# Software-pipelining changes in both layers: layer-0 norm and product order, and layer-1 sign/split granularity, bank evacuation and value refill order

A Trainium2 kernel in raw Bass, reviewed for correctness before it was run.

## The reference

~~~python
import numpy as np
import jax
import jax.numpy as jnp
def _softmax(x, axis=-1):
    return jax.nn.softmax(x, axis=axis)
def _gelu(x):
    return jax.nn.gelu(x, approximate=True)
def _silu(x):
    return jax.nn.silu(x)
def _sigmoid(x):
    return jax.nn.sigmoid(x)
def _layernorm(x, axis=-1, eps=1e-05):
    m = jnp.mean(x, axis=axis, keepdims=True)
    v = jnp.var(x, axis=axis, keepdims=True)
    return (x - m) / jnp.sqrt(v + eps)
def _scatter_add(tgt, idx, src, axis=0):
    return tgt.at[idx].add(src)
def _segment_sum(src, seg, n):
    return jax.ops.segment_sum(src, seg, n)
kernel_name = 'mk_adj_preln_d2_adj_r2_72ab54'
def setup_inputs(seed: int=0):
    np.random.seed(seed)
    _w = jnp.asarray
    def _rec_inputs():
        import jax
        import jax.numpy as jnp
        _gk = jax.random.key(seed)
        x = -0.0002928 + 1 * jax.random.normal(jax.random.fold_in(_gk, 1), (4096, 256), jnp.float32)
        _a = jax.random.bernoulli(jax.random.fold_in(_gk, 2), 0.00195312, (4096, 4096))
        adj = _a.astype(jnp.int32)
        return (x, adj)
    x, adj = _rec_inputs()
    def _L0_gnn_setup():
        import jax, jax.numpy as jnp
        import numpy as np
        N, D_IN, D_OUT = (4096, 256, 256)
        key = jax.random.key(seed)
        ks = jax.random.split(key, 8)
        scale_in = 1.0 / np.sqrt(D_IN)
        scale_cat = 1.0 / np.sqrt(2 * D_OUT)
        return {'x': jax.random.normal(ks[0], (N, D_IN), dtype=jnp.float32), 'adj': jax.random.randint(ks[1], (N, N), 0, 2, dtype=jnp.int32), 'W_self': jax.random.uniform(ks[2], (D_IN, D_OUT), jnp.float32, -scale_in, scale_in), 'b_self': jax.random.uniform(ks[3], (D_OUT,), jnp.float32, -scale_in, scale_in), 'W_nb': jax.random.uniform(ks[4], (D_IN, D_OUT), jnp.float32, -scale_in, scale_in), 'b_nb': jax.random.uniform(ks[5], (D_OUT,), jnp.float32, -scale_in, scale_in), 'W_comb': jax.random.uniform(ks[6], (2 * D_OUT, D_OUT), jnp.float32, -scale_cat, scale_cat), 'b_comb': jax.random.uniform(ks[7], (D_OUT,), jnp.float32, -scale_cat, scale_cat)}
    _L0_gnn_all = _L0_gnn_setup()
    _L0_gnn_in = {k: v for k, v in _L0_gnn_all.items() if k in ('W_self', 'b_self', 'W_nb', 'b_nb', 'W_comb', 'b_comb')}
    del _L0_gnn_all
    def _L1_gnn_setup():
        import jax, jax.numpy as jnp
        import numpy as np
        NEG_SLOPE = 0.2
        N, IN_DIM, OUT_DIM, N_HEADS = (2048, 256, 256, 4)
        D_K = OUT_DIM // N_HEADS
        key = jax.random.key(seed)
        k1, k2, k3, k4, k5 = jax.random.split(key, 5)
        H = jax.random.normal(k1, (N, IN_DIM), dtype=jnp.float32)
        A = jax.random.randint(k2, (N, N), 0, 2, dtype=jnp.int32)
        W = jax.random.normal(k3, (IN_DIM, OUT_DIM), dtype=jnp.float32) * (1.0 / np.sqrt(IN_DIM))
        a_l = jax.random.normal(k4, (N_HEADS, D_K), dtype=jnp.float32) * 0.1
        a_r = jax.random.normal(k5, (N_HEADS, D_K), dtype=jnp.float32) * 0.1
        return {'H': H, 'A': A, 'W': W, 'a_l': a_l, 'a_r': a_r}
    _L1_gnn_all = _L1_gnn_setup()
    _L1_gnn_in = {k: v for k, v in _L1_gnn_all.items() if k in ('W', 'a_l', 'a_r')}
    del _L1_gnn_all
    return {'x': x, 'adj': adj, 'L0_gnn_W_self': _L0_gnn_in['W_self'], 'L0_gnn_b_self': _L0_gnn_in['b_self'], 'L0_gnn_W_nb': _L0_gnn_in['W_nb'], 'L0_gnn_b_nb': _L0_gnn_in['b_nb'], 'L0_gnn_W_comb': _L0_gnn_in['W_comb'], 'L0_gnn_b_comb': _L0_gnn_in['b_comb'], 'L1_gnn_W': _L1_gnn_in['W'], 'L1_gnn_a_l': _L1_gnn_in['a_l'], 'L1_gnn_a_r': _L1_gnn_in['a_r']}
def reference(x, adj, L0_gnn_W_self, L0_gnn_b_self, L0_gnn_W_nb, L0_gnn_b_nb, L0_gnn_W_comb, L0_gnn_b_comb, L1_gnn_W, L1_gnn_a_l, L1_gnn_a_r):
    import jax
    import jax.numpy as jnp
    def _L0_gnn_ref(x, adj, W_self, b_self, W_nb, b_nb, W_comb, b_comb):
        import jax, jax.numpy as jnp
        import numpy as np
        N, D_IN, D_OUT = (4096, 256, 256)
        mask = (adj > 0).astype(x.dtype)
        deg = jnp.sum(mask, axis=1, keepdims=True)
        agg = mask @ x / jnp.maximum(deg, 1.0)
        self_f = x @ W_self + b_self
        nb_f = agg @ W_nb + b_nb
        combined = jnp.concatenate([self_f, nb_f], axis=-1)
        out = combined @ W_comb + b_comb
        return jax.nn.relu(out)
    def _L1_gnn_ref(H, A, W, a_l, a_r):
        import jax, jax.numpy as jnp
        import numpy as np
        NEG_SLOPE = 0.2
        N, IN_DIM, OUT_DIM, N_HEADS = (2048, 256, 256, 4)
        D_K = OUT_DIM // N_HEADS
        n = H.shape[0]
        mask = A + jnp.eye(n, dtype=A.dtype) > 0
        Wh = (H @ W).reshape(n, N_HEADS, D_K)
        sl = jnp.einsum('nhd,hd->nh', Wh, a_l)
        sr = jnp.einsum('nhd,hd->nh', Wh, a_r)
        e = jax.nn.leaky_relu(sl[:, :, None] + sr.T[None, :, :], negative_slope=NEG_SLOPE)
        e = jnp.where(mask[:, None, :], e, -jnp.inf)
        alpha = jnp.nan_to_num(jax.nn.softmax(e, axis=2), nan=0.0)
        out = jnp.einsum('nhm,mhd->nhd', alpha, Wh).reshape(n, OUT_DIM)
        return jax.nn.elu(out)
    h = jnp.maximum(_layernorm(x, axis=-1), 0.0)
    x = x + _L0_gnn_ref(h, adj, L0_gnn_W_self, L0_gnn_b_self, L0_gnn_W_nb, L0_gnn_b_nb, L0_gnn_W_comb, L0_gnn_b_comb)
    h = jnp.maximum(_layernorm(x, axis=-1), 0.0)
    x = x + _L1_gnn_ref(h, adj, L1_gnn_W, L1_gnn_a_l, L1_gnn_a_r)
    return x
_drawn_inputs = setup_inputs
def setup_inputs(seed=0):
    import zlib
    import numpy as np
    out = dict(_drawn_inputs(seed))
    spreads = {}
    factors = {'L0_gnn_b_self': 5.646, 'L0_gnn_b_nb': 5.091, 'L0_gnn_b_comb': 3.1, 'L1_gnn_a_l': 3.606}
    for name, (base, spread) in spreads.items():
        noise = np.random.default_rng([zlib.crc32(name.encode()), seed]).standard_normal(out[name].shape)
        drawn = base * np.exp(spread * noise) if base else spread * noise
        out[name] = jnp.asarray(drawn.astype(out[name].dtype))
    for name, factor in factors.items():
        out[name] = (out[name] * factor).astype(out[name].dtype)
    return out
~~~

## The kernel before

This version passed the check below.

Parts that the change does not touch are left out, as marked.

~~~python
from contextlib import ExitStack
import concourse.bass as bass
from concourse import mybir
F32 = mybir.dt.float32
F16 = mybir.dt.float16
BF16 = mybir.dt.bfloat16
F8 = mybir.dt.float8e4
I32 = mybir.dt.int32
I8 = mybir.dt.int8
U8 = mybir.dt.uint8
U16 = mybir.dt.uint16
ALU = mybir.AluOpType
ACT = mybir.ActivationFunctionType
AX_X = mybir.AxisListType.X
P = 128
N = 4096
D = 256
H = 4
DK = D // H
NK = N // (2 * P)
NT = 2 * NK
ONE = 0x38
WSCALE = 256.0
GSCALE = 16.0
VSCALE = 256.0
EPS = 1e-5
SLOPE = 0.2
DV = DK + 1
STRIP = 1024
NS = N // STRIP
NJ = STRIP // P
NG = H * NS
VBLK = 2 * DV
CH = 4
NCH = NK // CH
NQ = NK // 2
VSTEPS = 6
def build(nc, x, adj, W_self, b_self, W_nb, b_nb, W_comb, b_comb, W, a_l, a_r, out):
    own_d = nc.dram_tensor("own_scratch", (NK, P, 2 * D), F32, kind="Internal").ap()
    x1_d = nc.dram_tensor("x1_scratch", (NT, P, D), F32, kind="Internal").ap()
    wh_d = nc.dram_tensor("wh_scratch", (NT, P, D), F32, kind="Internal").ap()
    s_d = nc.dram_tensor("s_scratch", (NG, STRIP), F32, kind="Internal").ap()
    with ExitStack() as ctx:
        mask = ctx.enter_context(nc.sbuf_tensor("mask", [P, NK, N], U16))
        sr = ctx.enter_context(nc.sbuf_tensor("sr", [P, NT, 2 * H], F32))
        diag = ctx.enter_context(nc.sbuf_tensor("diag", [P, 2 * P], U16))
        ident = ctx.enter_context(nc.sbuf_tensor("ident", [P, P], F32))
# ... lines 48 to 51 left out
def layer0(nc, x, adj, W_self, b_self, W_nb, b_nb, W_comb, b_comb, W, a_l, a_r,
# ... lines 53 to 55 left out
    HALF = N // 2
    HK = NK // 2
    NP2 = NK // 2
    E1 = D + 2 * H
    with ExitStack() as ctx:
        def sb(name, shape, dt):
            return ctx.enter_context(nc.sbuf_tensor(name, shape, dt))
        def psum(name, shape, dt):
            return ctx.enter_context(nc.psum_tensor(name, shape, dt))
        def sem(name):
            return ctx.enter_context(nc.semaphore(name))
# ... lines 67 to 272 left out
        def _(pe):
            pe.wait_ge(weights_in, 16 * 9)
            pe.wait_ge(consts, 4)
            for i in range(2):
                for c in range(2):
                    for q in range(2):
                        last = nc.tensor.transpose(ps_t32[i][:, (q * 2 + c) * P:(q * 2 + c + 1) * P],
                                                   w_in[i][:, c, q * P:(q + 1) * P], ident[:, :])
                last.then_inc(wT_ready, 1)
            for c in range(2):
                for i in range(2):
                    if c == 0:
                        pe.wait_ge(wT_copied, i + 1)
                    for q in range(2):
                        last = nc.tensor.matmul(ps_mm[c][:, i * D:(i + 1) * D],
                                                wT[i][:, q, c * P:(c + 1) * P], wc[:, 2 * i + q, :],
                                                start=(i == 0 and q == 0), stop=(q == 1),
                                                skip_group_check=True)
                last.then_inc(wmm_ready, 1)
            pe.wait_ge(bwide_ready, 1)
            for q in range(4):
                last = nc.tensor.matmul(ps_t32[0][:, 0:D], bwide[:, q, :], wc[:, q, :],
                                        start=(q == 0), stop=(q == 3))
            last.then_inc(wmm_ready, 1)
            def transposes(k, b):
                pe.wait_ge(h_ready, k + 1)
                pe.wait_ge(hT_copied, k + 1)
                for q in range(4):
                    last = nc.tensor.transpose(ps_hT[b][:, q * P:(q + 1) * P],
                                               h[:, b, q * P:(q + 1) * P], ident[:, :])
                last.then_inc(hT_ready, 1)
            def products(k, b):
                pe.wait_ge(hT_copied, k + 3)
                pe.wait_ge(mm_free, 2 * k + 2)
                for e in range(2):
                    for c in range(2):
                        for hp, wp in ((0, 0), (0, 1), (1, 0)):
                            last = nc.tensor.matmul(ps_mm[2 * b + e][:, :],
                                                    hT[hp][:, b, (2 * e + c) * P:(2 * e + c + 1) * P],
                                                    ab[wp][:, c, :], start=(c == 0 and hp + wp == 0),
                                                    stop=(c == 1 and hp == 1))
                    last.then_inc(mm_ready, 1)
            transposes(0, 0)
            transposes(1, 1)
            pe.wait_ge(ab_ready, 3)
            with pe.Fori(0, NP2 - 1) as i:
                for b in range(2):
                    products(i * 2 + b, b)
                    transposes(i * 2 + (b + 2), b)
            products(NK - 2, 0)
            products(NK - 1, 1)
            def words(t, e):
                for f in range(2):
                    pe.wait_ge(bits_ready, t * 2 + (f + 1))
                    if not isinstance(t, int) or t >= 1:
                        pe.wait_ge(words_copied, t * 2 + (f - 1))
                    w = bits[:, f, :].bitcast(BF16)
                    for q in range(HK):
                        last = nc.tensor.transpose(ps_t[f][:, q * P:(q + 1) * P], w[:, q * P:(q + 1) * P],
                                                   identb[:, :])
                    last.then_inc(words_ready, 1)
            def sums(t, e, f):
                if f == 0:
                    pe.wait_ge(words_copied, t * 2 + 2)
                    if not isinstance(t, int) or t >= 2:
                        pe.wait_ge(x1_ready, t - 1)
                    hold(pe, waits_passed)
                m = mT[:, e, :].bitcast(F8).rearrange("p (k n b) -> p k b n", k=NK, b=2)
                for kk in range(f * HK, (f + 1) * HK):
                    for b in range(2):
                        last = nc.tensor.matmul(ps_a[e][:, :], m[:, kk, b, :], g[:, 2 * kk + b, :],
                                                start=(kk == 0 and b == 0), stop=(kk == NK - 1 and b == 1))
                if f == 1:
                    last.then_inc(agg_ready, 1)
            def turn_h1(t, e):
                pe.wait_ge(h1_ready, t + 1)
                if not isinstance(t, int) or t >= 1:
                    pe.wait_ge(h1T_copied, t)
                for c in range(2):
                    last = nc.tensor.transpose(ps_h[:, c * P:(c + 1) * P], h1[:, e, c * P:(c + 1) * P], ident[:, :])
                last.then_inc(h1T_ready, 1)
            def wh_product(t, e):
# ... lines 355 to 357 left out
                for c in range(2):
                    for hp, wp in ((0, 0), (0, 1), (1, 0)):
                        last = nc.tensor.matmul(ps_w[:, 0:E1], h1T[:, e, hp, c * P:(c + 1) * P],
                                                wext[:, wp, c, :], start=(c == 0 and hp + wp == 0),
                                                stop=(c == 1 and hp == 1))
                last.then_inc(wh_mm_ready, 1)
            def tile(t, e, first=False, final=False):
                sums(t, e, 0)
                if not final:
                    words(t + 1, 1 - e)
                if not first:
                    turn_h1(t - 1, 1 - e)
                sums(t, e, 1)
                if not first:
                    wh_product(t - 1, 1 - e)
            pe.wait_ge(consts, 6)
            words(0, 0)
            pe.wait_ge(mm_free, 2 * NK + 4)
            tile(0, 0, first=True)
            tile(1, 1)
            with pe.Fori(1, NK - 1) as k:
                for e in range(2):
                    tile(k * 2 + e, e)
            tile(NT - 2, 0)
            tile(NT - 1, 1, final=True)
            turn_h1(NT - 1, 1)
            wh_product(NT - 1, 1)
        @block.scalar
        def _(act):
            act.wait_ge(consts, 4)
            def norm(k, b):
                act.wait_ge(var_ready, k + 1)
                nc.scalar.activation(std, mv[:, :, 1], ACT.Sqrt, bias=eps[:, 0:1]).then_inc(std_ready, 1)
                act.wait_ge(norm_ready, k + 1)
                if not isinstance(k, int) or k >= 2:
                    act.wait_ge(hT_ready, k - 1)
                for e in range(2):
                    last = nc.scalar.activation(h[:, b, e * D:(e + 1) * D], xin[:, b, e * D:(e + 1) * D], ACT.Relu,
                                                bias=shift[:, e:e + 1], scale=rstd[:, e:e + 1])
                last.then_inc(h_ready, 1)
            def high_hT(k, b):
                act.wait_ge(hT_ready, k + 1)
                nc.scalar.activation(hT[0][:, b, :], ps_hT[b][:, :], ACT.Copy).then_inc(hT_high, 1)
            def highs(k, b):
                for e in range(2):
                    act.wait_ge(mm_ready, k * 2 + (e + 1))
                    nc.scalar.activation(g[:, bass.ds(k * 2 + e, 1), 0:D], ps_mm[2 * b + e][:, D:2 * D].unsqueeze(1),
                                         ACT.Copy, scale=GSCALE / WSCALE).then_inc(high_ready, 1)
            norm(0, 0)
            for i in range(2):
                act.wait_ge(wT_ready, i + 1)
                nc.scalar.activation(wT[i].rearrange("p q d -> p (q d)"), ps_t32[i], ACT.Copy
                                     ).then_inc(wT_copied, 1)
            norm(1, 1)
            for c in range(2):
                act.wait_ge(wmm_ready, c + 1)
                nc.scalar.activation(ab[0][:, c, :], ps_mm[c][:, :], ACT.Copy, scale=WSCALE).then_inc(ab_high, 1)
            high_hT(0, 0)
            high_hT(1, 1)
            act.wait_ge(wa_step, 8)
            nc.scalar.activation(wext[:, 0, :, :], w_raw, ACT.Copy, scale=WSCALE).then_inc(ab_high, 1)
            with act.Fori(0, NP2 - 1) as i:
                for b in range(2):
                    norm(i * 2 + (b + 2), b)
                    highs(i * 2 + b, b)
                    high_hT(i * 2 + (b + 2), b)
            highs(NK - 2, 0)
            highs(NK - 1, 1)
            def degrees(t):
                for f in range(2):
                    if not isinstance(t, int) or t or f:
                        act.wait_ge(deg_ready, t * 2 + f)
                    act.wait_ge(bits_ready, t * 2 + (f + 1))
                    nc.scalar.activation(junk[:, :], bits[:, f, :], ACT.Copy,
                                         accum_out=degp[:, bass.ds(t, 1), f:f + 1].rearrange("p o f -> p (o f)")
                                         ).then_inc(deg_ready, 1)
            def norm1(t, e):
                act.wait_ge(var1_ready, t + 1)
                nc.scalar.activation(std1[:, :], mv1[:, 1:2], ACT.Sqrt, bias=eps[:, 0:1]).then_inc(std1_ready, 1)
                act.wait_ge(norm1_ready, t + 1)
                if not isinstance(t, int) or t >= 2:
                    act.wait_ge(h1T_ready, t - 1)
                nc.scalar.activation(h1[:, e, :], x1[:, e, :], ACT.Relu, bias=shift1[:, 0:1], scale=rstd1[:, 0:1]
# ... lines 441 to 444 left out
            def copy_wh(t, e, k):
                act.wait_ge(wh_mm_ready, t + 1)
                if not isinstance(k, int) or k:
                    act.wait_ge(wh_out[e], k * 16)
                nc.scalar.activation(wh[:, e, :], ps_w[:, 0:D], ACT.Copy, scale=VSCALE / WSCALE).then_inc(wh_ready, 1)
# ... lines 450 to 477 left out
            high_h1T(NT - 1, 1)
            copy_wh(NT - 1, 1, NK - 1)
        @block.vector
        def _(dve):
            dve.sem_inc(hT_copied, 2)
            dve.sem_inc(mm_free, 4)
            def norm(k, b, i):
                dve.wait_ge(x_in[b], (i + 1) * 16)
                for e in range(2):
                    last = nc.vector.bn_stats(stats[:, e, :], xin[:, b, e * D:(e + 1) * D])
                last.then_inc(dve_step, 1)
                dve.wait_ge(dve_step, k * 2 + 1)
                if not isinstance(k, int) or k:
                    dve.wait_ge(h_ready, k)
                hold(dve, waits_passed)
                for e in range(2):
                    last = nc.vector.bn_aggr(mv[:, e, :], stats[:, e, :])
                last.then_inc(var_ready, 1)
                dve.wait_ge(std_ready, k + 1)
                nc.vector.reciprocal(rstd, std).then_inc(dve_step, 1)
                dve.wait_ge(dve_step, k * 2 + 2)
                nc.vector.scalar_tensor_tensor(shift, mv[:, :, 0], -1.0, rstd, ALU.mult, ALU.mult
                                               ).then_inc(norm_ready, 1)
            def low_hT(k, b):
                dve.wait_ge(hT_high, k + 1)
                nc.vector.tensor_tensor(hT[1][:, b, :], ps_hT[b][:, :], hT[0][:, b, :], ALU.subtract
                                        ).then_inc(hT_copied, 1)
            def outputs(k, b, i):
                if not isinstance(i, int) or i:
                    dve.wait_ge(own_out[b], i * 16)
                for e in range(2):
                    bank = ps_mm[2 * b + e]
                    dve.wait_ge(high_ready, k * 2 + (e + 1))
                    nc.vector.scalar_tensor_tensor(ownA[:, b, e * D:(e + 1) * D], bank[:, 0:D], 1.0 / WSCALE,
                                                   cbias, ALU.mult, ALU.add).then_inc(own_ready, 1)
                    nc.vector.scalar_tensor_tensor(g[:, bass.ds(k * 2 + e, 1), D:2 * D].rearrange("p o d -> p (o d)"),
                                                   bank[:, D:2 * D], GSCALE / WSCALE,
                                                   g[:, bass.ds(k * 2 + e, 1), 0:D].rearrange("p o d -> p (o d)"),
                                                   ALU.mult, ALU.subtract).then_inc(mm_free, 1)
            norm(0, 0, 0)
            norm(1, 1, 0)
            dve.wait_ge(weights_in, 16 * 9)
            nc.vector.tensor_copy(bwide, bcol.unsqueeze(2).to_broadcast([P, 4, P])).then_inc(bwide_ready, 1)
            n = 0
            for c in range(2):
                for i in range(2):
                    nc.vector.tensor_tensor(aprod, w_raw[:, c, 0:D], abc[:, i, :], ALU.mult).then_inc(wa_step, 1)
# ... lines 525 to 531 left out
            for c in range(2):
                dve.wait_ge(ab_high, c + 1)
                nc.vector.scalar_tensor_tensor(ab[1][:, c, :], ps_mm[c][:, :], WSCALE, ab[0][:, c, :],
                                               ALU.mult, ALU.subtract).then_inc(ab_ready, 1)
            dve.wait_ge(wmm_ready, 3)
            nc.vector.tensor_tensor(cbias, ps_t32[0][:, 0:D], bcomb, ALU.add).then_inc(ab_ready, 1)
            low_hT(0, 0)
            low_hT(1, 1)
            dve.wait_ge(ab_high, 3)
            nc.vector.scalar_tensor_tensor(wext[:, 1, :, :], w_raw, WSCALE, wext[:, 0, :, :],
                                           ALU.mult, ALU.subtract).then_inc(ab_ready, 1)
            dve.wait_ge(ab_ready, 4)
            def two_pairs(i):
                for b in range(2):
                    norm(i * 2 + (b + 2), b, i + 1)
                    outputs(i * 2 + b, b, i)
                    low_hT(i * 2 + (b + 2), b)
            two_pairs(0)
            with dve.Fori(1, NP2 - 1) as i:
                two_pairs(i)
            def to_bits(t):
                for f in range(2):
                    dve.wait_ge(stage_in[f], (t + 1) * 16)
                    if not (isinstance(t, int) and t == 0):
                        dve.wait_ge(words_ready, t * 2 + (f - 1))
                        dve.wait_ge(deg_ready, t * 2 + (f - 1))
                    nc.vector.tensor_scalar(bits[:, f, :], stage[:, f, :], 0.0, float(ONE), ALU.is_gt, ALU.mult
                                            ).then_inc(bits_ready, 1)
            def copy_words(t, e):
                for f in range(2):
                    dve.wait_ge(words_ready, t * 2 + (f + 1))
                    if not isinstance(t, int) or t >= 2:
                        if f == 0:
                            dve.wait_ge(agg_ready, t - 1)
# ... lines 566 to 568 left out
            def post(t, e, k):
                STEPS = 7
# ... lines 571 to 573 left out
                dve.wait_ge(deg_ready, t * 2 + 2)
                link(nc.vector.tensor_reduce(deg[:, 0:1], degp[:, bass.ds(t, 1), :], AX_X, ALU.add), 1)
                link(nc.vector.tensor_scalar(deg[:, 1:2], deg[:, 0:1], float(ONE), GSCALE / ONE, ALU.max, ALU.mult), 2)
                link(nc.vector.reciprocal(deg[:, 2:3], deg[:, 1:2]), 3)
# ... lines 578 to 581 left out
                link(nc.vector.scalar_tensor_tensor(part[:, :], ps_a[e][:, D:2 * D], deg[:, 2:3], part[:, :],
                                                    ALU.mult, ALU.add), 5)
                if not isinstance(t, int) or t >= 2:
                    dve.wait_ge(x1_out[e], k * 16)
                    dve.wait_ge(h1_ready, t - 1)
# ... lines 587 to 589 left out
                link(nc.vector.bn_stats(stats1[:, :], x1[:, e, :]), 6)
                if not isinstance(t, int) or t >= 1:
                    dve.wait_ge(h1_ready, t)
                hold(dve, waits_passed)
# ... lines 594 to 596 left out
                nc.vector.scalar_tensor_tensor(shift1[:, :], mv1[:, 0:1], -1.0, rstd1[:, :], ALU.mult, ALU.mult
                                               ).then_inc(norm1_ready, 1)
            def low_h1T(t, e):
                dve.wait_ge(h1T_high, t + 1)
                nc.vector.tensor_tensor(h1T[:, e, 1, :], ps_h[:, 0:D], h1T[:, e, 0, :], ALU.subtract
                                        ).then_inc(h1T_copied, 1)
            to_bits(0)
            outputs(NK - 2, 0, NP2 - 1)
            outputs(NK - 1, 1, NP2 - 1)
            copy_words(0, 0)
            to_bits(1)
            copy_words(1, 1)
            to_bits(2)
# ... lines 610 to 626 left out
def layer1(nc, x1_d, wh_d, s_d, mask32, sr, diag, ident, out):
# ... lines 628 to 630 left out
    WS = STRIP // 2
    ASIGN = NK + NK // 2
    with ExitStack() as ctx:
        def sb(name, shape, dt):
            return ctx.enter_context(nc.sbuf_tensor(name, shape, dt))
        def sem(name):
            return ctx.enter_context(nc.semaphore(name))
# ... lines 638 to 652 left out
        acc = [ctx.enter_context(nc.psum_tensor(f"acc{j}", [P, 512], F32)) for j in range(NJ)]
# ... lines 654 to 698 left out
        def _(sp):
            sp.wait_ge(s_row_ready, 1)
            sp.dma_start(s_d.rearrange("g (j p) -> (g j) p", p=P), s_row).then_inc(s_out, 16)
            sp.wait_ge(s_out, 16)
            def load_s(gr, slot):
                sp.dma_start(srow[:, bass.ds(slot, 1), :, :].rearrange("p a o n -> p (a o) n"),
                             s_d[bass.ds(gr, 1), :].partition_broadcast(P)).then_inc(s_in, 16)
            def load_x1(gr):
                sp.dma_start(x1s[:, :, :], x1_v[bass.ds(gr % NS, 1), bass.ds(gr // NS, 1)]
# ... lines 708 to 714 left out
            def next_s(gr):
                sp.wait_ge(act_signs, (gr + 1) * ASIGN)
                hold(sp, waits_passed)
                sp.wait_ge(dve_signs, (gr + 1) * (NT - ASIGN))
                sp.wait_ge(s_in, (gr + 2) * 16)
                load_s(gr + 2, gr % 2)
# ... lines 721 to 736 left out
        def _(pool):
            def load_wh(h):
                pool.dma_start(whx[:, :, 0:DK], wh_v[bass.ds(h, 1)].rearrange("o p t d -> p (o t) d")
                               ).then_inc(wh_in, 16)
            load_wh(0)
            pool.sem_inc(num_ready, 1)
            pool.sem_inc(val_step, VSTEPS)
            pool.wait_ge(rmax_ready, 1)
            nc.gpsimd.partition_all_reduce(rall, rmax, P, bass.bass_isa.ReduceOp.max
                                           ).then_inc(rall_ready, 1)
            nc.gpsimd.memset(whx[:, :, DK:DV], VSCALE).then_inc(ones_set, 1)
            pool.wait_ge(ones_set, 1)
            pool.wait_ge(fac_ready, 1)
            def values(h, first):
                pool.wait_ge(wh_in, (h + 1) * 16)
                for c in range(1 if first else 0, NCH):
                    if not first:
                        if c < NCH - 1:
                            pool.wait_ge(pe_pair, (h * NS - 1) * (NQ - 1) + (c + 1) * (CH // 2))
                        else:
                            pool.wait_ge(pe_bank, h * NS * NJ)
                    t0 = 2 * CH * c
                    for br in range(2):
                        n = (h * NCH + c) * VSTEPS + 3 * br
                        hi = val[:, t0:t0 + 2 * CH, br * VBLK:br * VBLK + DV]
                        lo = val[:, t0:t0 + 2 * CH, br * VBLK + DV:(br + 1) * VBLK]
                        f = fac[:, br, bass.ds(h, 1), t0:t0 + 2 * CH].rearrange("p o t -> p (o t)")
                        pool.wait_ge(val_step, n)
                        nc.gpsimd.tensor_tensor(vtmp[:, :, :], whx[:, t0:t0 + 2 * CH, :],
                                                f.unsqueeze(2).to_broadcast([P, 2 * CH, DV]), ALU.mult
                                                ).then_inc(val_step, 1)
                        pool.wait_ge(val_step, n + 1)
                        hold(pool, waits_passed)
                        nc.gpsimd.tensor_copy(hi, vtmp[:, :, :]).then_inc(val_step, 1)
                        pool.wait_ge(val_step, n + 2)
                        nc.gpsimd.tensor_tensor(lo, vtmp[:, :, :], hi, ALU.subtract).then_inc(val_step, 1)
            def finish(gr):
                YS = 3
                pool.wait_ge(plus_ready, gr * NJ + 2 * NJ)
                nc.gpsimd.tensor_tensor(num[:, :, :], total[:, :, 0:DV], total[:, :, DV:VBLK], ALU.add
                                        ).then_inc(num_ready, 1)
                pool.wait_ge(den_ready, gr + 1)
                pool.wait_ge(stored, (gr + 1) * 32)
                nc.gpsimd.tensor_tensor(y[:, :, :], num[:, :, 0:DK],
                                        den[:, 1, :].unsqueeze(2).to_broadcast([P, NJ, DK]), ALU.mult
                                        ).then_inc(y_step, 1)
                pool.wait_ge(y_step, gr * YS + 1)
                hold(pool, waits_passed)
                nc.gpsimd.tensor_scalar(ylow[:, :, :], y[:, :, :], 0.0, None, ALU.min).then_inc(ylow_ready, 1)
                pool.wait_ge(ylow_ready, gr + 1)
                hold(pool, waits_passed)
                nc.gpsimd.tensor_scalar(y[:, :, :], y[:, :, :], 0.0, -1.0, ALU.max, ALU.add).then_inc(y_step, 1)
                pool.wait_ge(y_step, gr * YS + 2)
                pool.wait_ge(exp_ready, gr + 1)
                nc.gpsimd.tensor_tensor(y[:, :, :], y[:, :, :], ylow[:, :, :], ALU.add).then_inc(y_step, 1)
                pool.wait_ge(y_step, gr * YS + 3)
                pool.wait_ge(x1_in, (gr + 1) * 16)
                nc.gpsimd.tensor_tensor(y[:, :, :], y[:, :, :], x1s[:, :, :], ALU.add).then_inc(y_ready, 1)
            values(0, True)
            with pool.Fori(0, H - 1) as h:
                pool.wait_ge(val_step, (h + 1) * (NCH * VSTEPS))
                pool.wait_ge(first_values, VSTEPS)
                load_wh(h + 1)
                with pool.Fori(0, NS - 1) as s:
                    finish(h * NS + s)
                values(h + 1, False)
                finish(h * NS + (NS - 1))
            with pool.Fori(0, NS) as s:
                finish(s + (H - 1) * NS)
        @block.tensor
        def _(pe):
            pe.wait_ge(s_compact, 1)
            nc.tensor.transpose(ps_s, s_c.rearrange("p h t -> p (h t)"), ident[:, :]).then_inc(sT_ready, 1)
            pe.wait_ge(s_row_ready, 1)
            pe.wait_ge(first_values, VSTEPS)
            def bytes_of(t):
                return t.bitcast(F8).rearrange("p (n b) -> p b n", b=2)
            with pe.Fori(0, NG) as gr:
                for k in range(NK):
                    if k % CH == 0:
                        pe.wait_ge(val_step, gr // NS * (NCH * VSTEPS) + (k // CH + 1) * VSTEPS)
                    if k % 2 == 0:
                        pe.wait_ge(split_ready, gr * NQ + (k // 2 + 1))
                        hold(pe, waits_passed)
                    for j in range(NJ):
                        if k == 0:
                            pe.wait_ge(minus_ready, gr * NJ + (j + 1))
                            pe.wait_ge(plus_ready, gr * NJ + (j + 1))
                            hold(pe, waits_passed)
                        for b in range(2):
                            first = k == 0 and b == 0
                            final = k == NK - 1 and b == 1
                            for br, m in enumerate((pos, neg)):
                                last = nc.tensor.matmul(
                                    acc[j][:, br * VBLK:(br + 1) * VBLK],
                                    bytes_of(m[:, k % 4, j * (P // 2):(j + 1) * (P // 2)])[:, b, :],
                                    val[:, 2 * k + b, br * VBLK:(br + 1) * VBLK],
                                    start=first and br == 0, stop=final, skip_group_check=True)
                        if k == NK - 1:
                            last.then_inc(pe_bank, 1)
                    if k % 2 == 1 and k < NK - 1:
                        last.then_inc(pe_pair, 1)
        @block.scalar
        def _(act):
# ... lines 841 to 845 left out
            nc.scalar.activation(fac[:, 2:4, :, :], ex, ACT.Exp).then_inc(fac_ready, 1)
            act.wait_ge(rbias_ready, 1)
            act.wait_ge(fac_ready, 1)
            act.sem_inc(minus_ready, NJ)
            def sign(gr, k, b):
                if not (isinstance(gr, int) and k < 4):
                    act.wait_ge(neg_ready, gr * NQ + (k // 2 - 1))
                nc.scalar.activation(sign_bytes(sgn, k, b), srow[:, bass.ds(gr % 2, 1), 0, :].rearrange("p o n -> p (o n)"),
                                     ACT.Sign, bias=rbias[:, 0, bass.ds(gr, 1), 2 * k + b]).then_inc(act_signs, 1)
            def read_minus(gr):
                for j in range(NJ):
                    act.wait_ge(pe_bank, gr * NJ + (j + 1))
                    if j == 0:
                        act.wait_ge(num_ready, gr + 1)
                    nc.scalar.activation(total[:, j, :], acc[j][:, VBLK:2 * VBLK], ACT.Copy,
                                         scale=fac_col(fac, 3, gr, j)).then_inc(minus_ready, 1)
            def group(gr, first):
                act.wait_ge(s_in, (gr + 1) * 16)
                for k in range(NK):
                    for b in range(2):
                        if not dve_has(k, b):
                            sign(gr, k, b)
                    if k == 1 and not first:
                        read_minus(gr - 1)
                    if k == 13 and not first:
                        act.wait_ge(ylow_ready, gr)
                        nc.scalar.activation(ylow[:, :, :], ylow[:, :, :], ACT.Exp).then_inc(exp_ready, 1)
            group(0, True)
            with act.Fori(1, NG) as gr:
                group(gr, False)
            read_minus(NG - 1)
            act.wait_ge(ylow_ready, NG)
            nc.scalar.activation(ylow[:, :, :], ylow[:, :, :], ACT.Exp).then_inc(exp_ready, 1)
        @block.vector
        def _(dve):
# ... lines 881 to 890 left out
            for h in range(H):
                for i, sign in enumerate((1.0, -1.0)):
                    last = nc.vector.tensor_scalar(rbias[:, i, h * NS:(h + 1) * NS, :],
                                                   r_c[:, h, :].unsqueeze(1).to_broadcast([P, NS, NT]),
                                                   sign, None, ALU.mult)
            last.then_inc(rbias_ready, 1)
# ... lines 897 to 906 left out
            for k in range(NK):
                blk = mask32[:, k, k * P:(k + 1) * P]
                last = nc.vector.tensor_tensor(blk, blk, diag[:, :].bitcast(I32), ALU.bitwise_or)
            last.then_inc(self_edges, 1)
            dve.wait_ge(wh_in, 16)
# ... lines 912 to 922 left out
                dve.wait_ge(first_values, 3 * br + 2)
                nc.vector.tensor_tensor(lo, vtmp0, hi, ALU.subtract).then_inc(first_values, 1)
                dve.wait_ge(first_values, 3 * br + 3)
            dve.wait_ge(self_edges, 1)
            dve.wait_ge(rbias_ready, 1)
            dve.sem_inc(plus_ready, NJ)
            def split(gr, q, first):
                for k in (2 * q, 2 * q + 1):
                    if dve_has(k, 1):
                        nc.vector.tensor_scalar(sign_bytes(sgn, k, 1),
                                                srow[:, bass.ds(gr % 2, 1), 0, :].rearrange("p o n -> p (o n)"),
                                                rbias[:, 1, bass.ds(gr, 1), 2 * k + 1], float(ONE), ALU.is_lt,
                                                ALU.mult).then_inc(dve_signs, 1)
                        dve.wait_ge(dve_signs, gr * (NT - ASIGN) + sum(dve_has(i, 1) for i in range(k + 1)))
                dve.wait_ge(act_signs, gr * ASIGN + sum(not dve_has(i, b) for i in range(2 * q + 2) for b in range(2)))
                if q >= 2:
                    dve.wait_ge(pe_pair, gr * (NQ - 1) + (q - 1))
                elif not first and q == 0:
                    dve.wait_ge(pe_pair, gr * (NQ - 1))
                elif not first:
                    dve.wait_ge(pe_bank, gr * NJ)
                slot = 2 * (q % 2)
                m = mask32[:, 2 * q:2 * q + 2, bass.ds((gr % NS) * WS, WS)]
                sg = sgn[:, slot:slot + 2, :].bitcast(I32)
                nc.vector.tensor_tensor(neg[:, slot:slot + 2, :], sg, m, ALU.bitwise_and).then_inc(neg_ready, 1)
                dve.wait_ge(neg_ready, gr * NQ + (q + 1))
                nc.vector.tensor_tensor(pos[:, slot:slot + 2, :], neg[:, slot:slot + 2, :], m, ALU.bitwise_xor
                                        ).then_inc(split_ready, 1)
            def read_plus(gr):
                for j in range(NJ):
                    dve.wait_ge(minus_ready, gr * NJ + (NJ + j + 1))
                    nc.vector.scalar_tensor_tensor(total[:, j, :], acc[j][:, 0:VBLK], fac_col(fac, 2, gr, j),
                                                   total[:, j, :], ALU.mult, ALU.add).then_inc(plus_ready, 1)
            def denominators(gr):
                dve.wait_ge(num_ready, gr + 2)
                nc.vector.tensor_scalar(den[:, 0, :], num[:, :, DK], 1e-30, None, ALU.max).then_inc(den_step, 1)
                dve.wait_ge(den_step, gr + 1)
                nc.vector.reciprocal(den[:, 1, :], den[:, 0, :]).then_inc(den_ready, 1)
            def group(gr, first):
                dve.wait_ge(s_in, (gr + 1) * 16)
                for q in range(NQ):
                    split(gr, q, first)
                    if q == 0 and not first:
                        read_plus(gr - 1)
                    if q == 5 and not first:
                        denominators(gr - 1)
            group(0, True)
            with dve.Fori(1, NG) as gr:
                group(gr, False)
            read_plus(NG - 1)
            denominators(NG - 1)
def hold(eng, waits_passed):
    eng.sem_inc(waits_passed, 1)
def dve_has(k, b):
    return b == 1 and k % 2 == 1
def sign_bytes(sgn, k, b):
    return sgn[:, k % 4, :].rearrange("p (n b) -> p b n", b=2)[:, b, :]
def fac_col(fac, i, gr, j):
    return fac[:, i, :, :].rearrange("p h t -> p (h t)")[:, bass.ds(gr * NJ + j, 1)]
_INS = ["x", "adj", "L0_gnn_W_self", "L0_gnn_b_self", "L0_gnn_W_nb", "L0_gnn_b_nb", "L0_gnn_W_comb",
        "L0_gnn_b_comb", "L1_gnn_W", "L1_gnn_a_l", "L1_gnn_a_r"]
def kernel(**inputs):
# ... lines 985 to 987 left out
    from concourse.bass_utils import run_bass_kernel_spmd as _run
    nc = _bacc.Bacc("TRN2", target_bir_lowering=False, num_devices=1)
    arrays, args = {}, []
    for name in _INS:
        a = _np.ascontiguousarray(inputs[name])
        arrays[f"in_{name}"] = a
        args.append(nc.dram_tensor(f"in_{name}", a.shape, _mybir.dt.from_np(a.dtype), kind="ExternalInput").ap())
    out = nc.dram_tensor("out", (N, D), F32, kind="ExternalOutput").ap()
    build(nc, *args, out)
    r = _run(nc, [arrays], core_ids=[0])
    return r.results[0]["out"]
~~~

## The change

The change shortens stalls at the pipeline seams. In layer 0 the norm is cut into variance, standard-deviation and factor steps, the low half of the transposed activations moves a step later, and each pair's products straddle the next pair's transposes. In layer 1 the DVE sign is issued ahead of the split, and the second pair is split one k at a time so that PE can start k=2 sooner. The reads of the previous group's banks move behind more sign work. Pool computes a head's last sums before refilling the last value chunk, and semaphore targets are rebased through `splits` and `SPLITS`.

~~~diff
--- before.py
+++ after.py
@@ -300,28 +300,31 @@
                 for q in range(4):
                     last = nc.tensor.transpose(ps_hT[b][:, q * P:(q + 1) * P],
                                                h[:, b, q * P:(q + 1) * P], ident[:, :])
                 last.then_inc(hT_ready, 1)
-            def products(k, b):
-                pe.wait_ge(hT_copied, k + 3)
-                pe.wait_ge(mm_free, 2 * k + 2)
-                for e in range(2):
-                    for c in range(2):
-                        for hp, wp in ((0, 0), (0, 1), (1, 0)):
-                            last = nc.tensor.matmul(ps_mm[2 * b + e][:, :],
-                                                    hT[hp][:, b, (2 * e + c) * P:(2 * e + c + 1) * P],
-                                                    ab[wp][:, c, :], start=(c == 0 and hp + wp == 0),
-                                                    stop=(c == 1 and hp == 1))
-                    last.then_inc(mm_ready, 1)
+            def products(k, b, e):
+                if e == 0:
+                    pe.wait_ge(hT_copied, k + 3)
+                    pe.wait_ge(mm_free, 2 * k + 2)
+                for c in range(2):
+                    for hp, wp in ((0, 0), (0, 1), (1, 0)):
+                        last = nc.tensor.matmul(ps_mm[2 * b + e][:, :],
+                                                hT[hp][:, b, (2 * e + c) * P:(2 * e + c + 1) * P],
+                                                ab[wp][:, c, :], start=(c == 0 and hp + wp == 0),
+                                                stop=(c == 1 and hp == 1))
+                last.then_inc(mm_ready, 1)
             transposes(0, 0)
             transposes(1, 1)
             pe.wait_ge(ab_ready, 3)
+            products(0, 0, 0)
+            products(0, 0, 1)
             with pe.Fori(0, NP2 - 1) as i:
                 for b in range(2):
-                    products(i * 2 + b, b)
+                    products(i * 2 + (b + 1), 1 - b, 0)
                     transposes(i * 2 + (b + 2), b)
-            products(NK - 2, 0)
-            products(NK - 1, 1)
+                    products(i * 2 + (b + 1), 1 - b, 1)
+            products(NK - 1, 1, 0)
+            products(NK - 1, 1, 1)
             def words(t, e):
                 for f in range(2):
                     pe.wait_ge(bits_ready, t * 2 + (f + 1))
                     if not isinstance(t, int) or t >= 1:
@@ -384,11 +387,12 @@
             wh_product(NT - 1, 1)
         @block.scalar
         def _(act):
             act.wait_ge(consts, 4)
-            def norm(k, b):
+            def stds(k):
                 act.wait_ge(var_ready, k + 1)
                 nc.scalar.activation(std, mv[:, :, 1], ACT.Sqrt, bias=eps[:, 0:1]).then_inc(std_ready, 1)
+            def norm(k, b):
                 act.wait_ge(norm_ready, k + 1)
                 if not isinstance(k, int) or k >= 2:
                     act.wait_ge(hT_ready, k - 1)
                 for e in range(2):
@@ -402,13 +406,15 @@
                 for e in range(2):
                     act.wait_ge(mm_ready, k * 2 + (e + 1))
                     nc.scalar.activation(g[:, bass.ds(k * 2 + e, 1), 0:D], ps_mm[2 * b + e][:, D:2 * D].unsqueeze(1),
                                          ACT.Copy, scale=GSCALE / WSCALE).then_inc(high_ready, 1)
+            stds(0)
             norm(0, 0)
             for i in range(2):
                 act.wait_ge(wT_ready, i + 1)
                 nc.scalar.activation(wT[i].rearrange("p q d -> p (q d)"), ps_t32[i], ACT.Copy
                                      ).then_inc(wT_copied, 1)
+            stds(1)
             norm(1, 1)
             for c in range(2):
                 act.wait_ge(wmm_ready, c + 1)
                 nc.scalar.activation(ab[0][:, c, :], ps_mm[c][:, :], ACT.Copy, scale=WSCALE).then_inc(ab_high, 1)
@@ -417,10 +423,11 @@
             act.wait_ge(wa_step, 8)
             nc.scalar.activation(wext[:, 0, :, :], w_raw, ACT.Copy, scale=WSCALE).then_inc(ab_high, 1)
             with act.Fori(0, NP2 - 1) as i:
                 for b in range(2):
+                    stds(i * 2 + (b + 2))
+                    highs(i * 2 + b, b)
                     norm(i * 2 + (b + 2), b)
-                    highs(i * 2 + b, b)
                     high_hT(i * 2 + (b + 2), b)
             highs(NK - 2, 0)
             highs(NK - 1, 1)
             def degrees(t):
@@ -480,9 +487,9 @@
         @block.vector
         def _(dve):
             dve.sem_inc(hT_copied, 2)
             dve.sem_inc(mm_free, 4)
-            def norm(k, b, i):
+            def variances(k, b, i):
                 dve.wait_ge(x_in[b], (i + 1) * 16)
                 for e in range(2):
                     last = nc.vector.bn_stats(stats[:, e, :], xin[:, b, e * D:(e + 1) * D])
                 last.then_inc(dve_step, 1)
@@ -492,8 +499,9 @@
                 hold(dve, waits_passed)
                 for e in range(2):
                     last = nc.vector.bn_aggr(mv[:, e, :], stats[:, e, :])
                 last.then_inc(var_ready, 1)
+            def factors(k):
                 dve.wait_ge(std_ready, k + 1)
                 nc.vector.reciprocal(rstd, std).then_inc(dve_step, 1)
                 dve.wait_ge(dve_step, k * 2 + 2)
                 nc.vector.scalar_tensor_tensor(shift, mv[:, :, 0], -1.0, rstd, ALU.mult, ALU.mult
@@ -513,10 +521,12 @@
                     nc.vector.scalar_tensor_tensor(g[:, bass.ds(k * 2 + e, 1), D:2 * D].rearrange("p o d -> p (o d)"),
                                                    bank[:, D:2 * D], GSCALE / WSCALE,
                                                    g[:, bass.ds(k * 2 + e, 1), 0:D].rearrange("p o d -> p (o d)"),
                                                    ALU.mult, ALU.subtract).then_inc(mm_free, 1)
-            norm(0, 0, 0)
-            norm(1, 1, 0)
+            variances(0, 0, 0)
+            factors(0)
+            variances(1, 1, 0)
+            factors(1)
             dve.wait_ge(weights_in, 16 * 9)
             nc.vector.tensor_copy(bwide, bcol.unsqueeze(2).to_broadcast([P, 4, P])).then_inc(bwide_ready, 1)
             n = 0
             for c in range(2):
@@ -535,18 +545,18 @@
                                                ALU.mult, ALU.subtract).then_inc(ab_ready, 1)
             dve.wait_ge(wmm_ready, 3)
             nc.vector.tensor_tensor(cbias, ps_t32[0][:, 0:D], bcomb, ALU.add).then_inc(ab_ready, 1)
             low_hT(0, 0)
-            low_hT(1, 1)
             dve.wait_ge(ab_high, 3)
             nc.vector.scalar_tensor_tensor(wext[:, 1, :, :], w_raw, WSCALE, wext[:, 0, :, :],
                                            ALU.mult, ALU.subtract).then_inc(ab_ready, 1)
             dve.wait_ge(ab_ready, 4)
             def two_pairs(i):
                 for b in range(2):
-                    norm(i * 2 + (b + 2), b, i + 1)
+                    variances(i * 2 + (b + 2), b, i + 1)
+                    low_hT(i * 2 + (b + 1), 1 - b)
+                    factors(i * 2 + (b + 2))
                     outputs(i * 2 + b, b, i)
-                    low_hT(i * 2 + (b + 2), b)
             two_pairs(0)
             with dve.Fori(1, NP2 - 1) as i:
                 two_pairs(i)
             def to_bits(t):
@@ -599,8 +609,9 @@
             def low_h1T(t, e):
                 dve.wait_ge(h1T_high, t + 1)
                 nc.vector.tensor_tensor(h1T[:, e, 1, :], ps_h[:, 0:D], h1T[:, e, 0, :], ALU.subtract
                                         ).then_inc(h1T_copied, 1)
+            low_hT(NK - 1, 1)
             to_bits(0)
             outputs(NK - 2, 0, NP2 - 1)
             outputs(NK - 1, 1, NP2 - 1)
             copy_words(0, 0)
@@ -746,11 +757,11 @@
                                            ).then_inc(rall_ready, 1)
             nc.gpsimd.memset(whx[:, :, DK:DV], VSCALE).then_inc(ones_set, 1)
             pool.wait_ge(ones_set, 1)
             pool.wait_ge(fac_ready, 1)
-            def values(h, first):
+            def values(h, first, chunks):
                 pool.wait_ge(wh_in, (h + 1) * 16)
-                for c in range(1 if first else 0, NCH):
+                for c in chunks:
                     if not first:
                         if c < NCH - 1:
                             pool.wait_ge(pe_pair, (h * NS - 1) * (NQ - 1) + (c + 1) * (CH // 2))
                         else:
@@ -769,13 +780,15 @@
                         hold(pool, waits_passed)
                         nc.gpsimd.tensor_copy(hi, vtmp[:, :, :]).then_inc(val_step, 1)
                         pool.wait_ge(val_step, n + 2)
                         nc.gpsimd.tensor_tensor(lo, vtmp[:, :, :], hi, ALU.subtract).then_inc(val_step, 1)
-            def finish(gr):
-                YS = 3
+            def sums(gr):
                 pool.wait_ge(plus_ready, gr * NJ + 2 * NJ)
                 nc.gpsimd.tensor_tensor(num[:, :, :], total[:, :, 0:DV], total[:, :, DV:VBLK], ALU.add
                                         ).then_inc(num_ready, 1)
+            def finish(gr):
+                YS = 3
+                pool.wait_ge(num_ready, gr + 2)
                 pool.wait_ge(den_ready, gr + 1)
                 pool.wait_ge(stored, (gr + 1) * 32)
                 nc.gpsimd.tensor_tensor(y[:, :, :], num[:, :, 0:DK],
                                         den[:, 1, :].unsqueeze(2).to_broadcast([P, NJ, DK]), ALU.mult
@@ -791,18 +804,22 @@
                 nc.gpsimd.tensor_tensor(y[:, :, :], y[:, :, :], ylow[:, :, :], ALU.add).then_inc(y_step, 1)
                 pool.wait_ge(y_step, gr * YS + 3)
                 pool.wait_ge(x1_in, (gr + 1) * 16)
                 nc.gpsimd.tensor_tensor(y[:, :, :], y[:, :, :], x1s[:, :, :], ALU.add).then_inc(y_ready, 1)
-            values(0, True)
+            values(0, True, range(1, NCH))
             with pool.Fori(0, H - 1) as h:
                 pool.wait_ge(val_step, (h + 1) * (NCH * VSTEPS))
                 pool.wait_ge(first_values, VSTEPS)
                 load_wh(h + 1)
                 with pool.Fori(0, NS - 1) as s:
+                    sums(h * NS + s)
                     finish(h * NS + s)
-                values(h + 1, False)
+                values(h + 1, False, range(NCH - 1))
+                sums(h * NS + (NS - 1))
+                values(h + 1, False, range(NCH - 1, NCH))
                 finish(h * NS + (NS - 1))
             with pool.Fori(0, NS) as s:
+                sums(s + (H - 1) * NS)
                 finish(s + (H - 1) * NS)
         @block.tensor
         def _(pe):
             pe.wait_ge(s_compact, 1)
@@ -814,10 +831,10 @@
             with pe.Fori(0, NG) as gr:
                 for k in range(NK):
                     if k % CH == 0:
                         pe.wait_ge(val_step, gr // NS * (NCH * VSTEPS) + (k // CH + 1) * VSTEPS)
-                    if k % 2 == 0:
-                        pe.wait_ge(split_ready, gr * NQ + (k // 2 + 1))
+                    if k % 2 == 0 or k == 3:
+                        pe.wait_ge(split_ready, gr * SPLITS + splits(k // 2, k % 2))
                         hold(pe, waits_passed)
                     for j in range(NJ):
                         if k == 0:
                             pe.wait_ge(minus_ready, gr * NJ + (j + 1))
@@ -848,9 +865,9 @@
             act.wait_ge(fac_ready, 1)
             act.sem_inc(minus_ready, NJ)
             def sign(gr, k, b):
                 if not (isinstance(gr, int) and k < 4):
-                    act.wait_ge(neg_ready, gr * NQ + (k // 2 - 1))
+                    act.wait_ge(neg_ready, gr * SPLITS + (splits(k // 2 - 2) if k >= 4 else k // 2 - 1))
                 nc.scalar.activation(sign_bytes(sgn, k, b), srow[:, bass.ds(gr % 2, 1), 0, :].rearrange("p o n -> p (o n)"),
                                      ACT.Sign, bias=rbias[:, 0, bass.ds(gr, 1), 2 * k + b]).then_inc(act_signs, 1)
             def read_minus(gr):
                 for j in range(NJ):
@@ -864,9 +881,9 @@
                 for k in range(NK):
                     for b in range(2):
                         if not dve_has(k, b):
                             sign(gr, k, b)
-                    if k == 1 and not first:
+                    if k == 3 and not first:
                         read_minus(gr - 1)
                     if k == 13 and not first:
                         act.wait_ge(ylow_ready, gr)
                         nc.scalar.activation(ylow[:, :, :], ylow[:, :, :], ACT.Exp).then_inc(exp_ready, 1)
@@ -925,30 +942,34 @@
                 dve.wait_ge(first_values, 3 * br + 3)
             dve.wait_ge(self_edges, 1)
             dve.wait_ge(rbias_ready, 1)
             dve.sem_inc(plus_ready, NJ)
-            def split(gr, q, first):
+            def signs(gr, q):
                 for k in (2 * q, 2 * q + 1):
                     if dve_has(k, 1):
                         nc.vector.tensor_scalar(sign_bytes(sgn, k, 1),
                                                 srow[:, bass.ds(gr % 2, 1), 0, :].rearrange("p o n -> p (o n)"),
                                                 rbias[:, 1, bass.ds(gr, 1), 2 * k + 1], float(ONE), ALU.is_lt,
                                                 ALU.mult).then_inc(dve_signs, 1)
-                        dve.wait_ge(dve_signs, gr * (NT - ASIGN) + sum(dve_has(i, 1) for i in range(k + 1)))
+            def split(gr, q, first):
+                dve.wait_ge(dve_signs, gr * (NT - ASIGN)
+                            + sum(dve_has(i, b) for i in range(2 * q + 2) for b in range(2)))
                 dve.wait_ge(act_signs, gr * ASIGN + sum(not dve_has(i, b) for i in range(2 * q + 2) for b in range(2)))
                 if q >= 2:
                     dve.wait_ge(pe_pair, gr * (NQ - 1) + (q - 1))
                 elif not first and q == 0:
                     dve.wait_ge(pe_pair, gr * (NQ - 1))
                 elif not first:
                     dve.wait_ge(pe_bank, gr * NJ)
-                slot = 2 * (q % 2)
-                m = mask32[:, 2 * q:2 * q + 2, bass.ds((gr % NS) * WS, WS)]
-                sg = sgn[:, slot:slot + 2, :].bitcast(I32)
-                nc.vector.tensor_tensor(neg[:, slot:slot + 2, :], sg, m, ALU.bitwise_and).then_inc(neg_ready, 1)
-                dve.wait_ge(neg_ready, gr * NQ + (q + 1))
-                nc.vector.tensor_tensor(pos[:, slot:slot + 2, :], neg[:, slot:slot + 2, :], m, ALU.bitwise_xor
-                                        ).then_inc(split_ready, 1)
+                for i, (k0, k1) in enumerate(((2, 3), (3, 4)) if q == 1 else ((2 * q, 2 * q + 2),)):
+                    slot = k0 % 4
+                    n = k1 - k0
+                    m = mask32[:, k0:k1, bass.ds((gr % NS) * WS, WS)]
+                    sg = sgn[:, slot:slot + n, :].bitcast(I32)
+                    nc.vector.tensor_tensor(neg[:, slot:slot + n, :], sg, m, ALU.bitwise_and).then_inc(neg_ready, 1)
+                    dve.wait_ge(neg_ready, gr * SPLITS + splits(q, i))
+                    nc.vector.tensor_tensor(pos[:, slot:slot + n, :], neg[:, slot:slot + n, :], m, ALU.bitwise_xor
+                                            ).then_inc(split_ready, 1)
             def read_plus(gr):
                 for j in range(NJ):
                     dve.wait_ge(minus_ready, gr * NJ + (NJ + j + 1))
                     nc.vector.scalar_tensor_tensor(total[:, j, :], acc[j][:, 0:VBLK], fac_col(fac, 2, gr, j),
@@ -960,18 +981,22 @@
                 nc.vector.reciprocal(den[:, 1, :], den[:, 0, :]).then_inc(den_ready, 1)
             def group(gr, first):
                 dve.wait_ge(s_in, (gr + 1) * 16)
                 for q in range(NQ):
+                    signs(gr, q)
+                    if q == 1 and not first:
+                        read_plus(gr - 1)
                     split(gr, q, first)
-                    if q == 0 and not first:
-                        read_plus(gr - 1)
-                    if q == 5 and not first:
+                    if q == 2 and not first:
                         denominators(gr - 1)
             group(0, True)
             with dve.Fori(1, NG) as gr:
                 group(gr, False)
             read_plus(NG - 1)
             denominators(NG - 1)
+def splits(q, i=0):
+    return q + 1 + (1 if q > 1 else i)
+SPLITS = splits(NQ - 1)
 def hold(eng, waits_passed):
     eng.sem_inc(waits_passed, 1)
 def dve_has(k, b):
     return b == 1 and k % 2 == 1
~~~

## The check

The check is the build for the chip, then a run in the instruction-level simulator with its race detector on. The run must end, and the outputs must be finite and agree with the reference within bounds. The ways it can end:

A. it passes
B. a data race: two accesses to the same memory (SBUF, PSUM or DRAM) that nothing orders, a PSUM bank conflict among them
C. a semaphore race: a wait that different increments can meet, or an increment or clear that is not ordered with a wait and can change what the wait sees
D. deadlock or hang: instructions wait on each other for ever, whether the build finds the cycle, the simulator stops, or the run times out
E. NaN or inf turns up in an output or on the way
F. wrong values: finite, but they differ from the reference by more than the check allows
G. a read of memory that was never written or still holds another tile's data, or an access out of bounds
H. the build refuses the kernel: no space, an operand or instruction that the hardware rules do not allow, or a check of the builder such as low-precision accumulation
I. the chip stops the program with an error

## The review, before the run

Constants: NK=16, NT=32, NQ=8, NP2=8, NJ=8, ASIGN=24, SPLITS=9.

**Layer 0, PE.**
- The prologue does products(0). The loop (i=0..6) covers products 1..14 and transposes 2..15, and the tail does products(15). `mm_ready` still rises in (k, e) order.
- `hT` reuse: `high_hT(k+2)` waits for transposes(k+2). PE issues those after both halves of products(k), so this is safe.
- `ps_hT` reuse: transposes(k+2) waits `hT_copied` k+3, which is low_hT(k). Safe.
- `ps_mm`: `pe.wait_ge(mm_free, 2 * k + 2)` means outputs(k-2) is done for both banks. Safe.

**Layer 0, ACT and DVE.**
- `std`: stds(k+1) needs variances(k+1), which follows factors(k) on DVE. Safe.
- `mv`, `rstd`, `shift`: variances(k) waits `h_ready` k, so norm(k-1) has finished with them. Safe.
- Deadlock, step k: DVE runs variances(k+2), low_hT(k+1), factors(k+2), outputs(k). ACT runs stds(k+2), highs(k), norm(k+2), high_hT(k+2). PE runs half of products(k+1), transposes(k+2), then the other half. Each wait points to an earlier step or an earlier place in this one. The tail `low_hT(NK - 1, 1)` precedes the work that needs it.

**Layer 1, Pool.**
- `num_ready` starts at 1, so sums(gr) makes it gr+2, which matches both finish and denominators.
- `num` is overwritten only after finish(gr), which waited `den_ready`. Safe.
- At a head boundary, chunks 0..2 need, of PE's work, only pairs of the old group. The sums need read_plus, and chunk 3 needs `pe_bank`. PE needs chunk 3 only at k=12. No cycle.
- The `val_step` numbering is unchanged by the chunk lists.

**Layer 1, banks.** read_minus after k=3 and read_plus at q=1 still gate PE's first write per bank through `minus_ready` and `plus_ready`. DVE still follows ACT on each bank. Safe.

**Layer 1, split counts.** Per group, neg and pos each increment 9 times: q=0 gives 1, q=1 gives 2 and 3, q=2 gives 4, and q=7 gives 9.
- PE waits 1, 2, 3, 4, 5, ..., 9 at k=0, 2, 3, 4, 6, ..., 14. Correct.
- `dve_signs` target is 8gr+q+1. Correct.
- `pos` and `neg` reuse keeps its `pe_pair` and `pe_bank` waits. Correct.

**Layer 1, reuse of `sgn` by ACT.** This place deserves the least trust. `sign(gr, k, b)` writes slot k%4 and must follow the neg that read that slot, the one for k-4. The new wait is `splits(k // 2 - 2) if k >= 4 else k // 2 - 1`.
- k=0,1 target 9gr-1, the previous group's q=6. Correct.
- k=2,3 target 9gr, the previous group's q=7. Correct.
- k=4,5 target splits(0)=1, which covers k=0 and 1. Correct.
- k=6 targets splits(1)=2, the neg of k=2 (slot 2). Correct.
- k=7 also targets splits(1)=2, because `i` defaults to 0. Slot 3 is read by the neg of k=3, which is increment 3 (`splits(1, 1)`). The wait is one short.
- k>=8 targets 4 and up. Correct.

So `sign(gr, 7, 0)` writes the even bytes of `sgn` slot 3. DVE's `tensor_tensor(neg[:, slot:slot + n, :], sg, m, ALU.bitwise_and)` for k=3 reads all 2048 bytes of that slot.

After neg(2), DVE still has pos(2) and then neg(3) to run. ACT's signs for k=4..6 wait for at most 2, and no other wait on ACT implies increment 3. DVE's own byte of k=7 is safe by engine order and the `neg_ready` wait.

In time, ACT first runs two 1024-element signs for k=6, about 2 µs. DVE needs two 512-word operations, so the values probably come out right. The accesses are nevertheless unordered in every group, including gr=0, and a detector that follows semaphore order should report them.

Dtypes, shapes and numerics are otherwise unchanged; one-k slices of `neg`, `pos` and `mask32` are regular.

Chances: A 14%, B 76%, C 3%, D 3%, E 0.5%, F 1.5%, G 0.5%, H 1%, I 0.5%.
Forecast: B

## The result

The version failed with a data race.

~~~text
RaceCondition: Single-core race (core 0)
WRITE(sgn) without proper synchronization with prior op READ(sgn) which is DVE instruction #720, but this WRITE is only synchronized with DVE instructions through #718.
Prior Instruction I-3406 : DVE TensorTensor out=[dt.int32@neg_set+1536:[[2048, 128], [1, 512]]] in=[dt.int32@sgn_set+1536:[[2048, 128], [1, 512]], dt.int32@mask_set+6144:[[32768, 128], [1, 512]]] op=AluOpType.bitwise_and  update:S[neg_ready]++1
Current Instruction I-2971 : ACT Activation wait:S[neg_ready]>=2 out=[dt.int8@sgn_set+6144:[[8192, 128], [2, 1024]]] in=[dt.float32@srow_set:[[2048, 128], [1, 1024]], dt.float32@rbias_set+14:[[1024, 128], [32, 1]], 1, 0] func=ActivationFunctionType.Sign  update:S[act_signs]++1
~~~

## The repair

A later version passed the same check. Against the failing version:

~~~diff
--- before.py
+++ after.py
@@ -860,19 +860,19 @@
             act.wait_ge(expo_ready, 1)
             nc.scalar.activation(fac[:, 0, :, :], dr, ACT.Exp)
             nc.scalar.activation(fac[:, 1, :, :], dr, ACT.Exp, scale=SLOPE)
             nc.scalar.activation(fac[:, 2:4, :, :], ex, ACT.Exp).then_inc(fac_ready, 1)
             act.wait_ge(rbias_ready, 1)
             act.wait_ge(fac_ready, 1)
             act.sem_inc(minus_ready, NJ)
             def sign(gr, k, b):
                 if not (isinstance(gr, int) and k < 4):
-                    act.wait_ge(neg_ready, gr * SPLITS + (splits(k // 2 - 2) if k >= 4 else k // 2 - 1))
+                    act.wait_ge(neg_ready, gr * SPLITS + (splits(k // 2 - 2, k % 2) if k >= 4 else k // 2 - 1))
                 nc.scalar.activation(sign_bytes(sgn, k, b), srow[:, bass.ds(gr % 2, 1), 0, :].rearrange("p o n -> p (o n)"),
                                      ACT.Sign, bias=rbias[:, 0, bass.ds(gr, 1), 2 * k + b]).then_inc(act_signs, 1)
             def read_minus(gr):
                 for j in range(NJ):
                     act.wait_ge(pe_bank, gr * NJ + (j + 1))
                     if j == 0:
                         act.wait_ge(num_ready, gr + 1)
                     nc.scalar.activation(total[:, j, :], acc[j][:, VBLK:2 * VBLK], ACT.Copy,
                                          scale=fac_col(fac, 3, gr, j)).then_inc(minus_ready, 1)
~~~

## Why

**The fault.** `sgn` holds four slots, and ACT's `sign(gr, k, b)` writes slot `k % 4`. It must therefore come after the `neg` that read that slot for `k - 4`. The changed line that should ensure this is `act.wait_ge(neg_ready, gr * SPLITS + (splits(k // 2 - 2) if k >= 4 else k // 2 - 1))`.

Before the change, DVE read two slots per `neg`. For k=7 the target was `gr * NQ + 2`, the q=1 instruction, which covered both k=2 and k=3. The change cuts q=1 into `((2, 3), (3, 4))`. The increments of a group are now 1 for k=0 and 1, 2 for k=2 alone, 3 for k=3 alone, then 4 to 9 for q=2 to 7.

The new wait calls `splits(k // 2 - 2)` with `i` left at 0. For k=7 that is `splits(1)` = 1 + 1 + 0 = 2, which covers only k=2. The `neg` that reads slot 3 is increment 3.

**The message.** Each field decodes to this place in group 0:
- **The write.** The output `sgn_set+6144` in int8 is 3 × 2048, so slot 3, and step 2 from the first byte means b=0. The bias `rbias_set+14` is `rbias[:, 0, 0, 14]`, so gr=0 and 2k+b=14, hence k=7. The wait printed is `S[neg_ready]>=2`.
- **The read.** `sgn_set+1536` in int32 is 3 × 512, slot 3. `mask_set+6144` is 3 × 2048 words, so k=3 with column offset 0.
- **The gap.** DVE issues neg for k=2, pos for k=2, neg for k=3. If those are #718, #719 and #720, the wait for 2 covers #718 and leaves #720 open, as the tool says. This numbering is read from code order; the message prints only #720's operands.

No earlier ACT wait supplies the missing edge. ACT's signs for k=4 to 6 ask for at most 2. In later groups `read_minus` waits on `pe_bank` and `num_ready`, which concern earlier groups.

**The repair.** One line changes: `splits(k // 2 - 2)` becomes `splits(k // 2 - 2, k % 2)`. For k=7 this gives `splits(1, 1)` = 3, so the ACT write waits for the completion of the `neg` that read slot 3. The missing order is supplied, so this is a cure and not a silencing.

- k=4 and k=6 keep 1 and 2.
- k≥8 is unchanged, since `splits` ignores `i` when q > 1.
- k=5 becomes `splits(0, 1)` = 2 where 1 would do. This over-wait plays no part in the cure. It closes no cycle: of ACT's work in the group, neg for k=2 needs the signs up to k=3 and, in groups after the first, the `read_minus` that ACT issues before k=4, all of it ahead of k=5.

A form that leaves k=5 alone would add `i` only for q=1 (not run).

Everything else in the change, layer 0 and the Pool reordering included, stays as it was and passes in the later version.

**Not settled.** The run stopped at its first report, in group 0. That the same gap exists in groups 1 to 15 follows from the code. No run shows whether the values would have come out wrong.

## On a chip

It is a real ordering gap: no wait in the program holds the ACT write back until DVE has read slot 3, and a late DVE read would mix k=7 signs into the weights of k=3. From the code and the measured rates on the Trainium skill's VectorE and ScalarE pages ("VectorE: DVE Perf Modes" and "ScalarE: Activation LUTs"), DVE needs about 1.4 µs for pos(2) and neg(3) while ACT spends about 2 µs on the two k=6 signs first, so it would often win. The Trainium skill's page "SBUF — State Buffer" says a DVE instruction with two SBUF inputs can be fully blocked by a Pool instruction that reads SBUF, which could use up that margin; no chip run is shown.

## The review in hindsight

The forecast was right, and for the right cause. The deciding step was to write out the nine increments of a group and test the ACT target for each k separately: "k=7 also targets splits(1)=2, because `i` defaults to 0." It then checked that no other ACT wait implied increment 3, and that group 0 was affected too, which is the group the tool reported.

One step was looser than the rest. "so the values probably come out right" compares the two engines' own durations only. DVE's `tensor_tensor` with two SBUF inputs can also be held up by Pool instructions that read SBUF, and Pool's `values` and `finish` issue such instructions. This does not touch the forecast, since the detector goes by order and not by time.

## What to carry to other kernels

When one instruction that signals a semaphore is cut into two, the old counts change meaning: a value that covered two slots may now cover one. Tabulate which buffer each increment frees, then recompute the target of every waiter on that semaphore, in every engine, for each index. A helper with a default argument deserves special care, since a call that leaves the argument out can build without complaint and, as here for k=7, wait for one step too few.
